# Normalised graph convolution layer and masked eight-head attention layer with residuals

A Trainium2 kernel in Tile, and a series of changes to it. Each change is traced through the code, then its result is given.

The kernel processes 128 graphs in 32 groups of four, in 33 software-pipelined blocks, with a full block cut into the parts W, Q, K, V and Y of seven steps. The dense projections use a two-level Winograd scheme on TensorE, accumulate in six fixed PSUM banks, and are read out by VectorE and ScalarE while GPSIMD takes part of the operand sums, the bias additions and the softmax scaling. Attention weights live in four fixed SBUF tiles `att_buf[0]` to `att_buf[3]`; each is scored, exponentiated, normalised and transposed in place before `attend` reads it. The `plan` dictionary places most small calls at a step such as `Q3` or `Q3b`, and calls in one list run in the order in which `at` added them. Program order under `tc.manual_schedule` and the semaphores derived from tile accesses order the engines.

## The inputs

The reference program's inputs, by name, type and shape:

~~~text
x: float32 [128, 128, 512]
adj: float32 [128, 128]
L0_gnn_weight: float32 [512, 512]
L0_gnn_bias: float32 [512]
L1_gnn_Wq: float32 [512, 512]
L1_gnn_bq: float32 [512]
L1_gnn_Wk: float32 [512, 512]
L1_gnn_bk: float32 [512]
L1_gnn_Wv: float32 [512, 512]
L1_gnn_bv: float32 [512]
L1_gnn_Wo: float32 [512, 512]
L1_gnn_bo: float32 [512]
~~~

## The kernel

This version passes the check below.

~~~python
from contextlib import ExitStack
import concourse.bass as bass
import concourse.tile as tile
from concourse import mybir
from concourse.masks import make_identity
from concourse._compat import with_exitstack
F32 = mybir.dt.float32
AF = mybir.ActivationFunctionType
ALU = mybir.AluOpType
AX = mybir.AxisListType
EPS = 1e-5
NEG = 1e9
A11, A12, S1, A22, S2, S3, S4 = range(7)
W11, T1, W21, T2, W22, T3, T4 = range(7)
P1, P5, P2, P6, P3, P7, P4 = PRODUCTS = (
    (A11, W11),
    (S1, T1),
    (A12, W21),
    (S2, T2),
    (S4, W22),
    (S3, T3),
    (A22, T4),
)
LEFT_AT = {A11: 0, A12: 4, S1: 11, A22: 18, S2: 25, S3: 29, S4: 33}
RIGHT_AT = {W11: 0, T1: 4, W21: 11, T2: 18, W22: 22, T3: 29, T4: 33}
SLOTS = 40
WINOGRAD_LEFT = ((4, 0, 1, True), (1, 1, 3, False), (5, 1, 0, True), (6, 2, 5, True))
WINOGRAD_RIGHT = ((4, 3, 1, True), (1, 1, 0, True), (5, 3, 1, True), (6, 2, 5, True))
PHASES = (((0, 0, 0), (3, 6, 1), (2, 2, 2), (1, 1, 3)), ((6, 3, 3), (5, 5, 0)), ((4, 4, 0),))
FIRST_LEFT = ((4, 0, 3, False), (5, 2, 3, True), (6, 1, 0, True), (2, 0, 2, False), (1, 1, 3, False))
FIRST_RIGHT = ((4, 0, 3, False), (5, 1, 3, True), (6, 2, 0, True), (1, 0, 1, False), (2, 2, 3, False))
SEVEN = ((3, 6, 0, 0), (0, 5, 0, 1), (2, 3, 0, 2), (1, 0, 0, 3), (4, 4, 1, 0), (5, 2, 1, 1), (6, 1, 1, 2))
def twice(t, at, n):
    return t[:, at[0] + n : at[1] + n + 1 : at[1] - at[0], :]
def combine_one(engine, t, at, step):
    out, x, y, minus = step
    engine.tensor_tensor(twice(t, at, out), twice(t, at, x), twice(t, at, y), ALU.subtract if minus else ALU.add)
def combine_within(engine, t, at, steps):
    for step in steps:
        combine_one(engine, t, at, step)
@with_exitstack
def kernel_body(
    ctx: ExitStack,
    tc: tile.TileContext,
    x: bass.AP,
    adj: bass.AP,
    w0: bass.AP,
    b0: bass.AP,
    wq: bass.AP,
    bq: bass.AP,
    wk: bass.AP,
    bk: bass.AP,
    wv: bass.AP,
    bv: bass.AP,
    wo: bass.AP,
    bo: bass.AP,
    out: bass.AP,
):
    nc = tc.nc
    B, N, D = x.shape
    P = 128
    H = 8
    HD = D // H
    NC = D // P
    GB = 4
    NG = B // GB
    SCALE = HD ** -0.5
    const = ctx.enter_context(tc.tile_pool(name="const", bufs=1))
    wp = ctx.enter_context(tc.tile_pool(name="wp", bufs=1))
    dp = ctx.enter_context(tc.tile_pool(name="dp", bufs=1, space=bass.MemoryType.DRAM))
    xp = ctx.enter_context(tc.tile_pool(name="xp", bufs=8))
    hp = ctx.enter_context(tc.tile_pool(name="hp", bufs=2))
    op = ctx.enter_context(tc.tile_pool(name="op", bufs=1))
    qp = ctx.enter_context(tc.tile_pool(name="qp", bufs=1))
    ap = ctx.enter_context(tc.tile_pool(name="ap", bufs=1))
    sp = ctx.enter_context(tc.tile_pool(name="sp", bufs=6))
    ps_c = ctx.enter_context(tc.tile_pool(name="ps_c", bufs=1, space=bass.MemoryType.PSUM))
    ps_t = ctx.enter_context(tc.tile_pool(name="ps_t", bufs=2, space=bass.MemoryType.PSUM))
    def small_bank(name):
        return ps_t.tile([P, 512], F32, tag="bank", name=name)
    bank = {k: ps_c.tile([P, 512], F32, tag=f"bank_{k}", name=f"bank_{k}") for k in ("a0", "a1", "d0", "d1", "b", "c")}
    turn = [0]
    att_buf = [ap.tile([P, H, P], F32, tag=f"att{b}", name=f"att{b}") for b in range(GB)]
    adj_sb, an = (att_buf[2][:, i, :] for i in range(2))
    ones = const.tile([P, P], F32, name="ones")
    bias_part = const.tile([P, 2, 256], F32, name="bias_part")
    nc.sync.dma_start(adj_sb, adj)
    xts = {}
    def load_x(g, halves=(0, 1)):
        for half in halves:
            t = xts[g, half] = xp.tile([P, 2, D], F32, tag="xt", name=f"xt_{g}_{half}")
            b = g * GB + 2 * half
            nc.sync.dma_start(t, x[b : b + 2].rearrange("b n f -> n b f"))
    w_sb, w_dram = {}, {}
    w_buf = [wp.tile([P, SLOTS, P], F32, tag=f"w{i}", name=f"w{i}") for i in range(3)]
    class Weight:
        def __init__(self, t):
            self.t = t
        def blocks(self, k):
            return self.t[:, RIGHT_AT[k] : RIGHT_AT[k] + 4, :].rearrange("p (c r) f -> p c (r f)", c=2)
        def slot(self, k, n):
            return self.t[:, RIGHT_AT[k] + n, :]
    def blocks_in_dram(w):
        return w.rearrange("(k c p) (o f) -> k o p c f", p=P, c=2, f=256)
    def load_w(name, w, t):
        w_sb[name] = Weight(t)
        for k, row, column in ((W11, 0, 0), (W21, 1, 0), (T1, 0, 1), (W22, 1, 1)):
            nc.sync.dma_start(w_sb[name].blocks(k), blocks_in_dram(w)[row, column])
    def keep_w(name):
        w_dram[name] = dp.tile([P, SLOTS, P], F32, tag=f"w_{name}", name=f"wd_{name}")
        nc.sync.dma_start(w_dram[name], w_sb[name].t)
    reloads = []
    def next_buffer():
        reloads.append(None)
        return w_buf[(len(reloads) - 1) % 3]
    def reload_w(name):
        w_sb[name] = Weight(next_buffer())
        nc.sync.dma_start(w_sb[name].t, w_dram[name])
    def load_b(name, b):
        t = const.tile([P, D], F32, name=f"b_{name}")
        nc.sync.dma_start(t, b.partition_broadcast(P))
        return t
    xts[0, 0] = xp.tile([P, 2, D], F32, tag="xt", name="xt_0_0")
    for b in range(2):
        nc.sync.dma_start(xts[0, 0][:, b, :], x[b])
    load_w("0", w0, w_buf[0])
    load_x(0, (1,))
    b0_bc = load_b("0", b0)
    load_x(1)
    load_w("q", wq, w_buf[1])
    bqk = const.tile([P, 2, NC], F32, name="bqk")
    with nc.allow_non_contiguous_dma(reason="two bias vectors, once"):
        nc.sync.dma_start(bqk[:, 0, :], bq.rearrange("(c p) -> p c", p=P))
        nc.sync.dma_start(bqk[:, 1, :], bk.rearrange("(c p) -> p c", p=P))
    load_w("k", wk, w_buf[2])
    bo_bc = load_b("o", bo)
    bv_c = const.tile([P, NC], F32, name="bv_c")
    with nc.allow_non_contiguous_dma(reason="one bias vector, once"):
        nc.sync.dma_start(bv_c, bv.rearrange("(c p) -> p c", p=P))
    load_x(2)
    ident = const.tile([P, P], F32, name="ident")
    mhalf = const.tile([P, 2], F32, name="mhalf")
    ant = const.tile([P, N], F32, name="ant")
    msk = const.tile([P, N], F32, name="msk")
    warm = const.tile([P, 1], F32, name="warm")
    def constants():
        nc.vector.memset(mhalf, -0.5)
        nc.vector.memset(ones, 1.0)
        nc.scalar.activation(warm, mhalf[:, 0:1], AF.Exp)
        make_identity(nc, ident)
        deg = const.tile([P, 1], F32, name="deg")
        nc.vector.tensor_reduce(deg, adj_sb, AX.X, ALU.add)
        degc = const.tile([P, 1], F32, name="degc")
        nc.vector.tensor_scalar(degc, deg, 1.1754944e-38, None, ALU.max)
        dis = const.tile([P, 1], F32, name="dis")
        nc.gpsimd.tensor_tensor(dis, degc, mhalf[:, 0:1], ALU.pow)
        pos = const.tile([P, 1], F32, name="pos")
        nc.vector.tensor_scalar(pos, deg, 0.0, None, ALU.is_gt)
        nc.vector.tensor_scalar(msk, adj_sb, 1.0, NEG, ALU.subtract, ALU.mult)
        ln1(0, 0, (0,))
        ln1(0, 0, (1,))
        disz = const.tile([P, 1], F32, name="disz")
        nc.vector.tensor_tensor(disz, dis, pos, ALU.mult)
        nc.vector.tensor_scalar(an, adj_sb, disz, None, ALU.mult)
        gcn_norm(0, 0)
        gcn_norm(0, 1)
        spin(9)
        pt_an = small_bank("pt_an")
        nc.tensor.transpose(pt_an[:, :N], an, ident)
        nc.vector.tensor_scalar(ant, pt_an[:, :N], disz, None, ALU.mult)
    def combine_w(name, engine, steps=(0, 1, 2, 3)):
        t = w_sb[name].blocks
        for k in steps:
            out, x, y, f = (
                (T3, W22, T1, ALU.subtract),
                (T2, T3, W11, ALU.add),
                (T4, W21, T2, ALU.subtract),
                (T1, T1, W11, ALU.subtract),
            )[k]
            engine.tensor_tensor(t(out), t(x), t(y), f)
    INNER = [((T1, W22), step) for step in FIRST_RIGHT[:3]]
    INNER += [((W21, T4), WINOGRAD_RIGHT[0])]
    INNER += [((T1, W22), step) for step in FIRST_RIGHT[3:]]
    INNER += [((W21, T4), step) for step in WINOGRAD_RIGHT[1:]]
    def combine_inner(name, engine, steps=range(9)):
        for k in steps:
            pair, step = INNER[k]
            combine_one(engine, w_sb[name].t, tuple(RIGHT_AT[b] for b in pair), step)
    wo_rows = []
    def load_wo():
        for y in range(2):
            t = xp.tile([P, 2, D], F32, tag="xt", name=f"wo_{y}")
            nc.sync.dma_start(t, wo[y * 256 : (y + 1) * 256].rearrange("(c p) f -> p c f", p=P))
            wo_rows.extend((t[:, 0], t[:, 1]))
    def output_bias_part(c):
        part = bias_part.rearrange("p y f -> p (y f)")
        if c == 0:
            nc.vector.tensor_scalar(part, wo_rows[0], bv_c[:, 0:1], None, ALU.mult)
        else:
            nc.vector.scalar_tensor_tensor(part, wo_rows[c], bv_c[:, c : c + 1], part, ALU.mult, ALU.add)
    def output_bias():
        pb = small_bank("pb")
        nc.tensor.matmul(pb, ones, bias_part.rearrange("p y f -> p (y f)"), start=True, stop=True)
        nc.vector.tensor_tensor(bo_bc, pb, bo_bc, ALU.add)
    third = att_buf[3][:, 0:NC].rearrange("p c f -> p (c f)")
    class Norm:
        def __init__(self, src, name):
            self.src = src
            self.st = sp.tile([P, 2, 6], F32, tag="st", name=f"st_{name}")
            self.mv = sp.tile([P, 2, 2], F32, tag="mv", name=f"mv_{name}")
            self.ve = sp.tile([P, 2], F32, tag="ve", name=f"ve_{name}")
            self.rs = sp.tile([P, 2], F32, tag="rs", name=f"rs_{name}")
            self.nb = sp.tile([P, 2], F32, tag="nb", name=f"nb_{name}")
        def scale(self, js):
            c = slice(js[0], js[-1] + 1)
            for j in js:
                nc.vector.bn_stats(self.st[:, j, :], self.src[:, j, :])
                nc.vector.bn_aggr(self.mv[:, j, :], self.st[:, j, :])
            nc.vector.tensor_scalar(self.ve[:, c], self.mv[:, c, 1], EPS, None, ALU.add)
            nc.gpsimd.tensor_tensor(self.rs[:, c], self.ve[:, c], mhalf[:, c], ALU.pow)
            for j in js:
                nc.gpsimd.tensor_scalar(
                    self.nb[:, j : j + 1], self.mv[:, j, 0:1], self.rs[:, j : j + 1], -1.0, ALU.mult, ALU.mult
                )
    def normalised(src, j, norm, name, start=False):
        rs, nb = norm.rs, norm.nb
        if start:
            h = third
        else:
            h = hp.tile([P, D], F32, tag="h", name=name)
        nc.scalar.activation(h, src[:, j, :], AF.Relu, bias=nb[:, j : j + 1], scale=rs[:, j : j + 1])
        return h
    def add_bias(t, bias):
        nc.gpsimd.tensor_tensor(t, t, bias.unsqueeze(1).to_broadcast([P, t.shape[1], D]), ALU.add)
    class Operands:
        def __init__(self, name):
            self.t = op.tile([P, SLOTS, P], F32, tag=name, name=name)
        def blocks(self, i):
            return self.t[:, LEFT_AT[i] : LEFT_AT[i] + 4, :].rearrange("p (c j) n -> p c j n", c=2)
        def slot(self, i, n):
            return self.t[:, LEFT_AT[i] + n, :]
        def blocks_of(self, b):
            half, j = divmod(b, 2)
            x, y = ((A11, A12), (S1, A22))[half]
            step = LEFT_AT[y] - LEFT_AT[x]
            t = self.t[:, LEFT_AT[x] : LEFT_AT[x] + 2 * step, :].rearrange("p (y s) n -> p y s n", y=2)
            return t[:, :, j : j + 3 : 2, :]
        def combine(self, engine, inner=True, then=None, within=None):
            t, then, within = self.blocks, then or engine, within or engine
            engine.tensor_tensor(t(S3), t(A11), t(S1), ALU.subtract)
            engine.tensor_tensor(t(S1), t(S1), t(A22), ALU.add)
            then.tensor_tensor(t(S2), t(S1), t(A11), ALU.subtract)
            then.tensor_tensor(t(S4), t(A12), t(S2), ALU.subtract)
            if inner:
                combine_within(within, self.t, (LEFT_AT[S1], LEFT_AT[S4]), FIRST_LEFT)
                combine_within(within, self.t, (LEFT_AT[A12], LEFT_AT[A22]), WINOGRAD_LEFT)
    op_mix, op_norm, op_att = (Operands(f"op_{k}") for k in "aho")
    tail = []
    class Projection:
        def __init__(self, a, w, region, weights_stay, first=None, inner=True, whole=None):
            self.a, self.w, self.region, self.stay, self.first = a, w, region, weights_stay, first
            self.inner, self.whole = inner, whole if inner else None
        def matmul(self, out, left, right, start):
            lhsT, rhs = (right, left) if self.stay else (left, right)
            nc.tensor.matmul(out, lhsT, rhs, start=start, stop=True, skip_group_check=True)
        def product(self, out, product, fresh):
            i, k = product
            out = out.rearrange("p (r f) -> p r f", r=2)
            left, right = self.left.blocks(i), self.right.blocks(k)
            for c in range(2):
                for r in range(2):
                    start = fresh and c == 0 and r == 0
                    if self.stay:
                        self.matmul(out[:, r], left[:, c], right[:, c, r * P : (r + 1) * P], start)
                    else:
                        self.matmul(out[:, r], left[:, c, r, :], right[:, c, :], start)
        def seven(self, product, fresh):
            i, k = product
            for x, y, b, place in SEVEN:
                self.matmul(
                    bank[f"d{b}"][:, place * P : (place + 1) * P],
                    self.left.slot(i, x),
                    self.right.slot(k, y),
                    fresh and place == 0,
                )
        def phase(self, out, product, n):
            i, k = product
            for m, (x, y, place) in enumerate(PHASES[n]):
                self.matmul(
                    out[:, place * P : (place + 1) * P],
                    self.left.slot(i, x),
                    self.right.slot(k, y),
                    n == 0 and m == 0,
                )
        def cut(self, half, y):
            t = self.region(half, y)
            return t.rearrange("p r (j f) -> p j r f" if self.stay else "p j (r f) -> p j r f", f=P)
        def add(self, dst, src, f=ALU.add):
            nc.vector.tensor_tensor(dst, dst, src, f)
        @staticmethod
        def diagonal(dst):
            d0, d1 = dst[:, 0, 0, :], dst[:, 1, 1, :]
            return bass.AP(d0.tensor, d0.offset, [d0.ap[0], [d1.offset - d0.offset, 2], d0.ap[-1]])
        def read(self, half, y, src):
            t = self.region(half, y)
            nc.vector.tensor_tensor(t, src.rearrange("p (r f) -> p r f", r=2), t, ALU.add)
        def read_first(self, half, y, src):
            if self.first is None:
                self.read(half, y, src)
            else:
                self.first(self.region(half, y), src.rearrange("p (r f) -> p r f", r=2), y)
        def read_seven(self, half, y, part, first=False):
            dst = self.cut(half, y)
            diagonal = self.diagonal(dst)
            m = [bank[f"d{b}"].rearrange("p (s f) -> p s f", f=P) for b in range(2)]
            columns = m[0][:, 0:2].unsqueeze(2).to_broadcast([P, 2, 2, P])
            if part == 1:
                self.add(dst[:, 1, 0], m[0][:, 3])
                self.add(diagonal, m[1][:, 1:3])
                self.add(dst[:, 0, 1], m[0][:, 2])
                self.add(diagonal, m[0][:, 2:4], ALU.subtract)
                return
            if first and self.first is not None:
                self.first(dst.rearrange("p j r f -> p r j f"), columns, y)
            else:
                self.add(dst.rearrange("p j r f -> p r j f"), columns)
            self.add(diagonal, m[1][:, 0:1].to_broadcast([P, 2, P]))
        def read_phase(self, half, y, src, n):
            dst, m = self.cut(half, y), src.rearrange("p (s f) -> p s f", f=P)
            if n == 0:
                self.add(dst[:, :, 0], m[:, 0:2])
                self.add(self.diagonal(dst), m[:, 2:4])
            elif n == 1:
                self.add(dst[:, 0, 1], m[:, 3])
                self.add(dst[:, 0, 1], m[:, 0])
            else:
                self.add(dst[:, 1], m[:, 0:1].to_broadcast([P, 2, P]))
        def step(self, n):
            a, inner = bank[f"a{turn[0]}"], self.inner
            t, m = self.region(1, 0), bank["c"]
            left = tail.pop(0) if n in (1, 2) and tail else None
            if left:
                left[0]()
            if n == 0:
                self.left, self.right = self.a(), w_sb[self.w]
                self.product(a, P1, True)
                self.read_first(0, 0, a)
            elif n == 1:
                if inner:
                    self.seven(P5, True)
                else:
                    self.product(bank["d0"], P5, True)
            elif n == 2:
                if inner:
                    self.phase(bank["b"], P2, 0)
                else:
                    self.product(bank["b"], P2, True)
            elif n == 3:
                self.product(a, P6, False)
                self.read_first(0, 1, a)
            elif n == 4:
                if inner:
                    self.phase(bank["b"], P2, 1)
                    self.seven(P3, False)
                    self.read_phase(0, 0, bank["b"], 1)
                else:
                    self.product(bank["d0"], P3, False)
            elif n == 5 and self.whole:
                self.phase(m, P4, 0)
                self.product(a, P7, False)
                self.whole(t[:, 0, :], m[:, : 2 * P], 0)
                self.whole(t[:, 1, P:], m[:, 3 * P :], 1)
                self.add(t[:, 0, :P], m[:, 2 * P : 3 * P])
                self.add(t[:, 0, :], a[:, : 2 * P])
                self.add(t[:, 1, P:], a[:, 3 * P :])
                turn[0] = 1 - turn[0]
            elif n == 5:
                self.product(a, P7, False)
                reads = [lambda: self.read_first(1, 0, a), lambda: self.read(1, 1, a)]
                for f in reads if self.stay else reads[::-1]:
                    f()
                turn[0] = 1 - turn[0]
            elif self.whole:
                self.phase(m, P4, 1)
                self.phase(bank["b"], P2, 2)
                self.whole(t[:, 1, :P], m[:, 3 * P :], 1)
                self.add(t[:, 1, :P], m[:, :P])
                self.read_phase(0, 0, bank["b"], 2)
                a = bank[f"a{1 - turn[0]}"]
                self.add(t[:, 1, :P], a[:, 2 * P : 3 * P])
                self.read(1, 1, a)
            elif inner:
                self.phase(bank["b"], P2, 2)
                self.phase(bank["c"], P4, 0)
                self.read_phase(0, 0, bank["b"], 2)
                self.read_phase(1, 0, bank["c"], 0)
                for k in (1, 2):
                    tail.append(
                        (
                            lambda k=k: self.phase(bank["c"], P4, k),
                            lambda k=k: self.read_phase(1, 0, bank["c"], k),
                        )
                    )
            else:
                self.product(bank["c"], P4, True)
                self.read(1, 0, bank["c"])
            if left:
                left[1]()
            if n == 2:
                if inner:
                    self.read_phase(0, 0, bank["b"], 0)
                else:
                    self.read(0, 0, bank["b"])
        def rest(self, n):
            inner = self.inner
            if n == 1:
                if inner:
                    self.read_seven(1, 1, 0, True)
                else:
                    self.read_first(1, 1, bank["d0"])
            elif n == 2 and inner:
                self.read_seven(1, 1, 1)
            elif n == 4:
                if inner:
                    self.read_seven(0, 1, 0)
                    self.read_seven(0, 1, 1)
                else:
                    self.read(0, 1, bank["d0"])
        def last(self):
            self.phase(bank["c"], P4, 2)
            self.read_phase(1, 0, bank["c"], 2)
        def steps(self):
            steps = [[lambda n=n: self.step(n), lambda n=n: self.rest(n)] for n in range(7)]
            if self.whole:
                steps[6].append(self.last)
            return steps
    scale1, op_a, op_h, op_o = {}, {}, {}, {}
    hs = {}
    def ln1(g, half, js=(0, 1)):
        if (g, half) not in scale1:
            scale1[g, half] = Norm(xts[g, half], f"1_{g}_{half}")
        scale1[g, half].scale(js)
    def gcn_norm(g, b):
        half, j = divmod(b, 2)
        hs[g, b] = normalised(xts[g, half], j, scale1[g, half], f"h_{g}_{b}", g == 1 and b == 2)
    def gcn_mix(g, b):
        if b == 0:
            op_a[g] = op_att if g == 1 else op_mix
        h = hs.pop((g, b))
        pa = small_bank(f"pa_{g}_{b}")
        for c in range(NC):
            nc.tensor.matmul(pa[:, c * P : (c + 1) * P], h[:, c * P : (c + 1) * P], ant, start=True, stop=True)
        src = pa.rearrange("p (y c n) -> p y c n", y=2, c=2)
        if g == 1 and b < 2:
            nc.vector.tensor_copy(op_a[g].blocks_of(b), src)
        else:
            nc.scalar.copy(op_a[g].blocks_of(b), src)
    def gcn_operands(g):
        op_a[g].combine(nc.vector if g < 3 else nc.gpsimd, g > 1, within=nc.gpsimd)
    def gcn_residual(g, half, js=(0, 1)):
        add_bias(xts[g, half][:, js[0] : js[-1] + 1, :], b0_bc)
    def residual_projection(g, a, w, inner):
        def region(half, y):
            return xts[g, half][:, :, y * 256 : (y + 1) * 256]
        return Projection(a, w, region, False, None, inner).steps()
    def gcn_weight(g):
        return residual_projection(g, lambda: op_a[g], "0", g > 1)
    def gcn_weight_plain(b):
        half, j = divmod(b, 2)
        w = w_sb["0"].blocks
        out = bank[("d0", "d1", "b", "c")[b]]
        for y, rows in enumerate(((w(W11), w(W21)), (w(T1), w(W22)))):
            for c in range(NC):
                block = ((A11, A12), (S1, A22))[half][c // 2]
                nc.tensor.matmul(
                    out[:, y * 256 : (y + 1) * 256],
                    op_a[0].slot(block, 2 * (c % 2) + j),
                    rows[c // 2][:, c % 2, :],
                    start=(c == 0),
                    stop=(c == NC - 1),
                )
        t = xts[0, half][:, j, :]
        nc.vector.tensor_tensor(t, out, t, ALU.add)
    def spin(n):
        for _ in range(n):
            nc.tensor.matmul(bank["a1"][:, :P], ones, ones, start=True, stop=True)
    scale2 = {}
    def ln2(g, half, js=(0, 1)):
        if (g, half) not in scale2:
            scale2[g, half] = Norm(xts[g, half], f"2_{g}_{half}")
        scale2[g, half].scale(js)
    def norm_h(g, b):
        half, j = divmod(b, 2)
        hs[g, b] = normalised(xts[g, half], j, scale2[g, half], f"h2_{g}_{b}", g == 0 and b == 2)
    def transpose_h(g, b):
        if b == 0:
            op_h[g] = op_norm
        h2 = hs.pop((g, b))
        pt = small_bank(f"pt_{g}_{b}")
        for c in range(NC):
            nc.tensor.transpose(pt[:, c * P : (c + 1) * P], h2[:, c * P : (c + 1) * P], ident)
        nc.scalar.copy(op_h[g].blocks_of(b), pt.rearrange("p (y c n) -> p y c n", y=2, c=2))
    def attention_operands(g):
        op_h[g].combine(nc.vector if g < 2 else nc.gpsimd, g > 0, within=nc.gpsimd)
    def attention_residual(g, half):
        add_bias(xts[g, half], bo_bc)
    qs, ks, vs = {}, {}, {}
    def qk(g, i):
        nm, store = (("q", qs), ("k", ks))[i]
        def region(half, y):
            if g not in store:
                store[g] = qp.tile([P, NC, GB * P], F32, tag=nm, name=f"{nm}_{g}")
            return store[g][:, 2 * y : 2 * y + 2, half * 256 : (half + 1) * 256]
        def first(dst, src, y):
            for r in range(2):
                oc = 2 * y + r
                nc.scalar.activation(dst[:, r], src[:, r], AF.Identity, bias=bqk[:, i, oc : oc + 1], scale=1.0)
        def part(dst, src, r):
            nc.scalar.activation(dst, src, AF.Identity, bias=bqk[:, i, r : r + 1], scale=1.0)
        return Projection(lambda: op_h[g], nm, region, True, first, g > 0, part if i == 1 else None).steps()
    def values(g):
        def region(half, y):
            if g not in vs:
                vs[g] = qp.tile([P, GB, D], F32, tag="v", name=f"v_{g}")
            return vs[g][:, 2 * half : 2 * half + 2, y * 256 : (y + 1) * 256]
        def first(dst, src, y):
            nc.scalar.copy(dst, src)
        return Projection(lambda: op_h[g], "v", region, False, first, g > 0).steps()
    maxima, sums = {}, {}
    def scores(g, b):
        cols = slice(b * P, (b + 1) * P)
        if b == 3:
            pair = [small_bank(f"pss_{g}_{b}_{p}") for p in range(2)]
        else:
            pair = [bank[k] for k in (("b", f"a{1 - turn[0]}") if b == 1 else ("d0", "d1"))]
        pss = [t.rearrange("q (c k) -> q c k", c=NC) for t in pair]
        for c in range(NC):
            for p in range(2):
                rows = slice(p * HD, (p + 1) * HD)
                nc.tensor.matmul(pss[p][:, c, :], qs[g][rows, c, cols], ks[g][rows, c, cols], start=True, stop=True)
        for p in range(2):
            dst = att_buf[b][:, p * NC : (p + 1) * NC, :]
            if masked_apart(g, b):
                nc.scalar.activation(dst, pss[p], AF.Copy, scale=SCALE)
            else:
                mask = msk.unsqueeze(1).to_broadcast([P, NC, P])
                nc.vector.scalar_tensor_tensor(dst, pss[p], SCALE, mask, ALU.mult, ALU.add)
    def masked_apart(g, b):
        return b == 3 and g < NG - 1
    def add_mask(g, b):
        att = att_buf[b]
        nc.gpsimd.tensor_tensor(att, att, msk.unsqueeze(1).to_broadcast([P, H, P]), ALU.add)
    def row_max(g, b):
        nmx = maxima[g, b] = sp.tile([P, H], F32, tag="nmx", name=f"nmx_{g}_{b}")
        nc.vector.tensor_reduce(nmx, att_buf[b], AX.X, ALU.max, negate=True)
    def exponentials(g, b, first, last):
        att, nmx = att_buf[b], maxima[g, b]
        if first == 0:
            sums[g, b] = sp.tile([P, H], F32, tag="sm", name=f"sm_{g}_{b}")
        sm = sums[g, b]
        for h in range(first, last):
            nc.scalar.activation(
                att[:, h, :], att[:, h, :], AF.Exp, bias=nmx[:, h : h + 1], scale=1.0, accum_out=sm[:, h : h + 1]
            )
    def softmax_end(g, b):
        att = att_buf[b]
        rsm = sp.tile([P, H], F32, tag="rsm", name=f"rsm_{g}_{b}")
        nc.vector.reciprocal(rsm, sums.pop((g, b)))
        nc.gpsimd.tensor_tensor(att, att, rsm.unsqueeze(2).to_broadcast([P, H, P]), ALU.mult)
    def transpose_att(g, b):
        att = att_buf[b]
        for p in range(2):
            pt = small_bank(f"paT_{g}_{b}_{p}")
            for c in range(NC):
                nc.tensor.transpose(pt[:, c * P : (c + 1) * P], att[:, p * NC + c, :], ident)
            dst = att[:, p * NC : (p + 1) * NC, :].rearrange("k c q -> k (c q)")
            nc.scalar.copy(dst, pt)
    def attend(g, b):
        if b == 0:
            op_o[g] = op_mix if g == NG - 1 else op_att
        aT = att_buf[b]
        if b == 2 or b == 3:
            po = small_bank(f"po_{g}_{b}")
        else:
            po = bank["b" if b == 0 else f"a{1 - turn[0]}"]
        for c in range(NC):
            for p in range(2):
                h = 2 * c + p
                nc.tensor.matmul(
                    po[p * HD : (p + 1) * HD, c * P : (c + 1) * P],
                    vs[g][:, b, h * HD : (h + 1) * HD],
                    aT[:, p * NC + c, :],
                    start=True,
                    stop=True,
                )
        nc.scalar.copy(op_o[g].blocks_of(b), po.rearrange("p (y c n) -> p y c n", y=2, c=2))
    def output_operands(g):
        op_o[g].combine(nc.vector if g == NG - 1 else nc.gpsimd, g < NG - 1, nc.gpsimd)
    def attention_out(g):
        inner = g < NG - 1
        return residual_projection(g, lambda: op_o[g], "o" if inner else "o last", inner)
    def store_half(g, half, cols=slice(0, D)):
        b = g * GB + 2 * half
        nc.sync.dma_start(out[b : b + 2].rearrange("b n f -> n b f")[:, :, cols], xts[g, half][:, :, cols])
    plan = {}
    def at(slot, place, f, *args):
        plan.setdefault((slot, place), []).append((f, *args))
    for t in range(-1, NG + 1):
        last = t == NG - 1
        if 0 <= t - 1 < NG - 1:
            g = t - 1
            at(t, "Q0b", row_max, g, 2)
            at(t, "Q2", exponentials, g, 2, 0, H // 2)
            at(t, "Q3", exponentials, g, 2, H // 2, H)
            at(t, "Q3b", softmax_end, g, 2)
            at(t, "K0b", row_max, g, 3)
            at(t, "K2", exponentials, g, 3, 0, H // 2)
            at(t, "K3", exponentials, g, 3, H // 2, H)
            at(t, "K3" if last else "K0", transpose_att, g, 2)
            at(t, "K4", softmax_end, g, 3)
            at(t, "K6b", transpose_att, g, 3)
            for b in range(GB):
                at(t, "V0", attend, g, b)
        if t == 0:
            at(0, "Q0b", ln2, 1, 0)
            at(0, "Q1b", ln2, 1, 1)
            at(0, "K6", norm_h, 1, 0)
            at(0, "K6", norm_h, 1, 1)
            at(1, "W0", transpose_h, 1, 0)
            at(1, "W0", norm_h, 1, 2)
            at(1, "W1", transpose_h, 1, 1)
            at(1, "W1", norm_h, 1, 3)
            at(1, "W2", transpose_h, 1, 2)
            at(1, "W3", transpose_h, 1, 3)
            at(1, "W3", attention_operands, 1)
            at(1, "W4", transpose_att, 0, 0)
            at(1, "Q4", transpose_att, 0, 1)
            at(2, "W6", attention_residual, 1, 0)
            at(2, "W6", attention_residual, 1, 1)
        elif 1 <= t + 1 < NG and t >= 0:
            g = t + 1
            at(t, "V0", ln2, g, 0)
            at(t, "V0", ln2, g, 1)
            at(t, "V5b", norm_h, g, 0)
            at(t, "V6", norm_h, g, 1)
            at(t, "Y1", transpose_h, g, 0)
            at(t, "Y1", norm_h, g, 2)
            at(t, "Y2", transpose_h, g, 1)
            at(t, "Y2", norm_h, g, 3)
            at(t, "Y3", transpose_h, g, 2)
            at(t, "Y4", transpose_h, g, 3)
            at(t, "Y5", attention_operands, g)
            at(t + 1, "W6", attention_residual, g, 0)
            at(t + 1, "W6", attention_residual, g, 1)
        if 1 < t <= NG:
            at(t, "Y3" if t == NG else "Q3" if last else "W3", store_half, t - 2, 1)
        if 3 <= t + 2 < NG:
            at(t, "W0", load_x, t + 2, (0,))
            at(t, "W4" if t > 1 else "W0", load_x, t + 2, (1,))
        if 2 <= t + 2 < NG:
            g = t + 2
            at(t, "Q3b", ln1, g, 0)
            at(t, "Q6b", ln1, g, 1)
            places = (("Q6b", "K1"), ("K0b", "K2"), ("K1b", "K3"), ("K2b", "K5"))
            for b, (norm, mix) in enumerate(places):
                at(t, norm, gcn_norm, g, b)
                at(t, mix, gcn_mix, g, b)
            at(t, "K5" if t > 0 else "V1b", gcn_operands, g)
            at(t, "Y1" if t > 0 else "K3", gcn_residual, g, 0)
            at(t, "Y2" if t > 0 else "K3", gcn_residual, g, 1)
        if 0 <= t < NG:
            g = t
            for b in (0, 1, 3, 2):
                at(t, "V0", scores, g, b)
            if t > 0:
                at(t, "V0", output_operands, t - 1)
            at(t, "V3b", row_max, g, 0)
            at(t, "V3b", exponentials, g, 0, 0, H // 2)
            at(t, "V4b", exponentials, g, 0, H // 2, H)
            at(t, "V6", softmax_end, g, 0)
            if last:
                at(t, "V5b", row_max, g, 1)
                at(t, "V5b", exponentials, g, 1, 0, H // 2)
                at(t, "V6", exponentials, g, 1, H // 2, H)
                at(t, "Y1b", softmax_end, g, 1)
                at(t, "Y2", transpose_att, g, 0)
                at(t, "Y4", transpose_att, g, 1)
            else:
                if t > 0:
                    at(t, "Y3b", row_max, g, 1)
                    at(t, "Y4", exponentials, g, 1, 0, H // 2)
                    at(t, "Y5b", exponentials, g, 1, H // 2, H)
                    at(t + 1, "W0", softmax_end, g, 1)
                    at(t, "Y6", transpose_att, g, 0)
                    at(t + 1, "K0" if t + 1 == NG - 1 else "Q1" if t > 1 else "Q2", transpose_att, g, 1)
                else:
                    at(t, "V4b", row_max, g, 1)
                    at(t, "V5b", exponentials, g, 1, 0, H // 2)
                    at(t, "V6", exponentials, g, 1, H // 2, H)
                    at(t + 1, "W3b", softmax_end, g, 1)
                at(*((t, "Y4") if t > 0 else (1, "W6")), add_mask, g, 3)
        if last:
            g = t
            at(t, "Y0", row_max, g, 2)
            at(t + 1, "W0", combine_w, "o last", nc.gpsimd)
            at(t, "Y1", exponentials, g, 2, 0, H)
            at(t, "Y1b", row_max, g, 3)
            at(t, "Y2b", softmax_end, g, 2)
            at(t, "Y3", exponentials, g, 3, 0, H)
            at(t, "Y4b", softmax_end, g, 3)
            at(t, "Y6", transpose_att, g, 2)
            at(t + 1, "W0", transpose_att, g, 3)
            for b in range(GB):
                at(t + 1, "W0", attend, g, b)
            at(t + 1, "W0", output_operands, g)
            at(t + 1, "Y4", store_half, g, 0, slice(0, 256))
            at(t + 1, "Y5", store_half, g, 0, slice(256, 512))
            at(t + 1, "Y6", store_half, g, 1, slice(256, 512))
    uses = ["v", "o"]
    for t in range(2, NG + 1):
        uses += ["0"] if t + 1 < NG else []
        uses += ["q", "k", "v"] if t < NG else []
        uses += ["o" if t < NG else "o last"]
    uses = iter(uses)
    def prefetch():
        for name in uses:
            if name == "o last":
                load_w(name, wo, next_buffer())
            else:
                reload_w(name)
            return
    def block(t, kind, g, dense_of):
        dense = dense_of(g) if 0 <= g < NG else None
        for n in range(7):
            for place, part in ((f"{kind}{n}", 0), (f"{kind}{n}b", 1), (f"{kind}{n}c", 2)):
                for f, *args in plan.get((t, place), ()):
                    f(*args)
                if dense is not None and part < len(dense[n]):
                    if n == 3 and part == 0 and t > 0 and (t, kind) != (1, "W"):
                        prefetch()
                    dense[n][part]()
    def prologue():
        constants()
        spin(5)
        gcn_mix(0, 0)
        gcn_mix(0, 1)
        ln1(0, 1)
        combine_w("0", nc.vector, (0, 1, 2))
        gcn_residual(0, 0, (0,))
        gcn_norm(0, 2)
        gcn_weight_plain(0)
        gcn_residual(0, 0, (1,))
        gcn_mix(0, 2)
        gcn_norm(0, 3)
        ln1(1, 0)
        ln1(1, 1)
        gcn_weight_plain(1)
        gcn_residual(0, 1)
        gcn_mix(0, 3)
        gcn_norm(1, 0)
        gcn_norm(1, 1)
        gcn_weight_plain(2)
        gcn_mix(1, 0)
        gcn_norm(1, 2)
        gcn_mix(1, 1)
        gcn_norm(1, 3)
        for b in (2, 3):
            gcn_mix(1, b)
        for half in range(2):
            gcn_residual(1, half)
        ln2(0, 0)
        gcn_operands(1)
        gcn_weight_plain(3)
        combine_w("0", nc.vector, (3,))
        ln2(0, 1)
        for n, product in enumerate(gcn_weight(1)):
            if n == 1:
                norm_h(0, 0)
                norm_h(0, 1)
            elif n == 2:
                transpose_h(0, 0)
                norm_h(0, 2)
            elif n == 3:
                transpose_h(0, 1)
                norm_h(0, 3)
                combine_w("q", nc.gpsimd)
            elif n == 4:
                transpose_h(0, 2)
            elif n == 5:
                transpose_h(0, 3)
                attention_operands(0)
            product[0]()
            product[1]()
        load_w("v", wv, op_att.t)
        load_wo()
        for n in range(4):
            at(0, f"Q{n}b", combine_w, "k", nc.vector, (n,))
            at(0, f"K{n}b", combine_w, "v", nc.vector, (n,))
            at(0, f"K{n + 2}", output_bias_part, n)
        at(0, "Q0", combine_inner, "0", nc.gpsimd)
        at(0, "Q2", keep_w, "0")
        at(0, "K0", combine_inner, "q", nc.gpsimd)
        at(0, "K2", keep_w, "q")
        at(1, "W0", combine_inner, "v", nc.gpsimd)
        at(1, "W2", keep_w, "v")
        at(1, "W3", load_w, "o", wo, op_att.t)
        at(0, "V0", combine_inner, "k", nc.gpsimd)
        at(0, "V2", keep_w, "k")
        at(1, "Q3b", combine_w, "o", nc.gpsimd)
        at(1, "K0", combine_inner, "o", nc.gpsimd)
        at(1, "K0", keep_w, "o")
        at(1, "W5", output_bias)
        at(1, "K1", attention_residual, 0, 0)
        at(1, "K5", attention_residual, 0, 1)
    with tc.manual_schedule(
        engines={
            mybir.EngineType.PE,
            mybir.EngineType.DVE,
            mybir.EngineType.Activation,
            mybir.EngineType.Pool,
            mybir.EngineType.SP,
        }
    ):
        prologue()
        for t in range(NG + 1):
            if t > 0:
                block(t, "W", t + 1, gcn_weight)
            if t < NG:
                block(t, "Q", t, lambda g: qk(g, 0))
                block(t, "K", t, lambda g: qk(g, 1))
                block(t, "V", t, values)
            block(t, "Y", t - 1, attention_out)
            if 0 < t < NG:
                store_half(t - 1, 0)
            elif t == NG:
                store_half(t - 1, 1, slice(0, 256))
_INS = [
    "x",
    "adj",
    "L0_gnn_weight",
    "L0_gnn_bias",
    "L1_gnn_Wq",
    "L1_gnn_bq",
    "L1_gnn_Wk",
    "L1_gnn_bk",
    "L1_gnn_Wv",
    "L1_gnn_bv",
    "L1_gnn_Wo",
    "L1_gnn_bo",
]
_OUTS = [((128, 128, 512), "float32")]
def kernel(**inputs):
    import numpy as _np
    import concourse.bacc as _bacc
    import concourse.tile as _tile
    from concourse import mybir as _mybir
    from concourse.bass_utils import run_bass_kernel_spmd as _run
    nc = _bacc.Bacc("TRN2", target_bir_lowering=False, num_devices=1)
    arrays, args = {}, []
    for name in _INS:
        a = _np.ascontiguousarray(inputs[name])
        arrays[f"in_{name}_dram"] = a
        args.append(nc.dram_tensor(f"in_{name}_dram", a.shape, _mybir.dt.from_np(a.dtype), kind="ExternalInput").ap())
    for i, (shape, dtype) in enumerate(_OUTS):
        dt = _mybir.dt.from_np(_np.dtype(dtype))
        args.append(nc.dram_tensor(f"out_{i}_dram", shape, dt, kind="ExternalOutput").ap())
    with _tile.TileContext(nc) as tc:
        kernel_body(tc, *args)
    r = _run(nc, [arrays], core_ids=[0])
    got = tuple(r.results[0][f"out_{i}_dram"] for i in range(len(_OUTS)))
    return got[0]
~~~

## The check

Each version is built for the chip and then run in the instruction-level simulator with its race detector on. The run must end, and the outputs must be finite and agree with the reference within bounds. A version can fail by a data race (a PSUM bank conflict among them), a semaphore race, a deadlock, NaN or inf, wrong values, a read of memory that it has not written, or a refusal by the build. The simulator fills memory that was never written with NaN and refuses most reads of bytes that still belong to an earlier tile. Tile gives a tile its slot at its first write; tiles of one tag take their slots in the order in which the code first writes them, while other ready work may be reordered; a deadlock over slots is found when the kernel is built.

## Change 1, to the kernel above

~~~diff
--- before.py
+++ after.py
@@ -193,14 +193,14 @@
             nc.sync.dma_start(t, wo[y * 256 : (y + 1) * 256].rearrange("(c p) f -> p c f", p=P))
             wo_rows.extend((t[:, 0], t[:, 1]))
     def output_bias_part(c):
-        part = bias_part.rearrange("p y f -> p (y f)")
+        part = bias_part
         if c == 0:
             nc.vector.tensor_scalar(part, wo_rows[0], bv_c[:, 0:1], None, ALU.mult)
         else:
             nc.vector.scalar_tensor_tensor(part, wo_rows[c], bv_c[:, c : c + 1], part, ALU.mult, ALU.add)
     def output_bias():
         pb = small_bank("pb")
-        nc.tensor.matmul(pb, ones, bias_part.rearrange("p y f -> p (y f)"), start=True, stop=True)
+        nc.tensor.matmul(pb, ones, bias_part, start=True, stop=True)
         nc.vector.tensor_tensor(bo_bc, pb, bo_bc, ALU.add)
     third = att_buf[3][:, 0:NC].rearrange("p c f -> p (c f)")
     class Norm:
@@ -361,16 +361,21 @@
             elif n == 4:
                 if inner:
                     self.phase(bank["b"], P2, 1)
+                    if self.whole:
+                        self.phase(m, P4, 0)
                     self.seven(P3, False)
                     self.read_phase(0, 0, bank["b"], 1)
+                    if self.whole:
+                        self.whole(t[:, 0, :], m[:, : 2 * P], 0)
+                        self.whole(t[:, 1, P:], m[:, 3 * P :], 1)
+                        self.add(t[:, 0, :P], m[:, 2 * P : 3 * P])
                 else:
                     self.product(bank["d0"], P3, False)
             elif n == 5 and self.whole:
-                self.phase(m, P4, 0)
+                self.phase(m, P4, 1)
                 self.product(a, P7, False)
-                self.whole(t[:, 0, :], m[:, : 2 * P], 0)
-                self.whole(t[:, 1, P:], m[:, 3 * P :], 1)
-                self.add(t[:, 0, :P], m[:, 2 * P : 3 * P])
+                self.whole(t[:, 1, :P], m[:, 3 * P :], 1)
+                self.add(t[:, 1, :P], m[:, :P])
                 self.add(t[:, 0, :], a[:, : 2 * P])
                 self.add(t[:, 1, P:], a[:, 3 * P :])
                 turn[0] = 1 - turn[0]
@@ -381,14 +386,13 @@
                     f()
                 turn[0] = 1 - turn[0]
             elif self.whole:
-                self.phase(m, P4, 1)
                 self.phase(bank["b"], P2, 2)
-                self.whole(t[:, 1, :P], m[:, 3 * P :], 1)
-                self.add(t[:, 1, :P], m[:, :P])
+                self.phase(m, P4, 2)
                 self.read_phase(0, 0, bank["b"], 2)
                 a = bank[f"a{1 - turn[0]}"]
                 self.add(t[:, 1, :P], a[:, 2 * P : 3 * P])
                 self.read(1, 1, a)
+                self.read_phase(1, 0, m, 2)
             elif inner:
                 self.phase(bank["b"], P2, 2)
                 self.phase(bank["c"], P4, 0)
@@ -665,7 +669,7 @@
             for b, (norm, mix) in enumerate(places):
                 at(t, norm, gcn_norm, g, b)
                 at(t, mix, gcn_mix, g, b)
-            at(t, "K5" if t > 0 else "V1b", gcn_operands, g)
+            at(t, "K2" if t > 0 else "V1b", gcn_operands, g)
             at(t, "Y1" if t > 0 else "K3", gcn_residual, g, 0)
             at(t, "Y2" if t > 0 else "K3", gcn_residual, g, 1)
         if 0 <= t < NG:
@@ -674,7 +678,7 @@
                 at(t, "V0", scores, g, b)
             if t > 0:
                 at(t, "V0", output_operands, t - 1)
-            at(t, "V3b", row_max, g, 0)
+            at(t, "V1b", row_max, g, 0)
             at(t, "V3b", exponentials, g, 0, 0, H // 2)
             at(t, "V4b", exponentials, g, 0, H // 2, H)
             at(t, "V6", softmax_end, g, 0)
@@ -687,12 +691,10 @@
                 at(t, "Y4", transpose_att, g, 1)
             else:
                 if t > 0:
-                    at(t, "Y3b", row_max, g, 1)
-                    at(t, "Y4", exponentials, g, 1, 0, H // 2)
-                    at(t, "Y5b", exponentials, g, 1, H // 2, H)
-                    at(t + 1, "W0", softmax_end, g, 1)
-                    at(t, "Y6", transpose_att, g, 0)
-                    at(t + 1, "K0" if t + 1 == NG - 1 else "Q1" if t > 1 else "Q2", transpose_att, g, 1)
+                    at(t, "V4b", row_max, g, 1)
+                    at(t, "Y1", exponentials, g, 1, 0, H // 2)
+                    at(t, "Y2", exponentials, g, 1, H // 2, H)
+                    at(t, "Y4", softmax_end, g, 1)
                 else:
                     at(t, "V4b", row_max, g, 1)
                     at(t, "V5b", exponentials, g, 1, 0, H // 2)
~~~

The change starts the P4 phases of the key projection one step earlier, moves several row_max, exponentials, softmax_end and gcn_operands calls, deletes two transpose_att lines of att_buf[0] and att_buf[1], and passes bias_part unflattened. Two things are to be checked: whether bias_part agrees in shape with wo_rows and pb wherever they meet, and whether att_buf[0] and att_buf[1] of every group are transposed when attend reads them.

`bias_part` is a [P, 2, 256] tile, while `wo_rows[c]` and `pb` are [P, 512]. Both sides count 512 values per partition, and the tile's two free dimensions are contiguous, so the walks pair the same elements. `product` already pairs a two-dimensional `left[:, c]` with a flat `out[:, r]`. This place holds.

`transpose_att` on buffers 0 and 1 remains for group 0 (W4 and Q4 of block 1) and for the last group (Y2 and Y4). The pair under `if t > 0:` is deleted and nothing replaces it. In groups 1 to 30 `attend` therefore reads `aT[:, p * NC + c, :]` with queries on the partitions, where the rows of `vs[g]` are keys. The first two graphs of each of these groups are summed over the wrong axis.

Two more faults exist. `gcn_operands` at K2 combines before `gcn_mix` at K3 and K5, from group 3 on. `steps[6].append(self.last)` stays, so phase 2 of P4 is run and read twice, in the keys of `b == 3`. In the order of the output, batches 4 and 5 are the first wrong ones, ahead of batch 7 and batch 12.

Verdict: it gives wrong values.

Result: the version gave wrong values.

~~~text
output 0 (128, 128, 512): relative error 8.670e-01 (under 2e-2 is asked for); farthest at (12, 0, 356): 22.943735122680664 for 2.987246513366699
~~~

## Change 2, to the kernel above

~~~diff
--- before.py
+++ after.py
@@ -5,6 +5,7 @@
 from concourse.masks import make_identity
 from concourse._compat import with_exitstack
 F32 = mybir.dt.float32
+U16 = mybir.dt.uint16
 AF = mybir.ActivationFunctionType
 ALU = mybir.AluOpType
 AX = mybir.AxisListType
@@ -81,9 +82,10 @@
     bank = {k: ps_c.tile([P, 512], F32, tag=f"bank_{k}", name=f"bank_{k}") for k in ("a0", "a1", "d0", "d1", "b", "c")}
     turn = [0]
     att_buf = [ap.tile([P, H, P], F32, tag=f"att{b}", name=f"att{b}") for b in range(GB)]
+    planes = ap.tile([P, H * P], F32, tag="planes", name="planes")
+    planes_dram = [dp.tile([P, 2, H * P], U16, tag=f"planes_{b}", name=f"planes_{b}") for b in range(GB)]
     adj_sb, an = (att_buf[2][:, i, :] for i in range(2))
-    ones = const.tile([P, P], F32, name="ones")
-    bias_part = const.tile([P, 2, 256], F32, name="bias_part")
+    bias_part, ones = planes[:, 0:D], planes[:, D : D + P]
     nc.sync.dma_start(adj_sb, adj)
     xts = {}
     def load_x(g, halves=(0, 1)):
@@ -193,14 +195,14 @@
             nc.sync.dma_start(t, wo[y * 256 : (y + 1) * 256].rearrange("(c p) f -> p c f", p=P))
             wo_rows.extend((t[:, 0], t[:, 1]))
     def output_bias_part(c):
-        part = bias_part.rearrange("p y f -> p (y f)")
+        part = bias_part
         if c == 0:
             nc.vector.tensor_scalar(part, wo_rows[0], bv_c[:, 0:1], None, ALU.mult)
         else:
             nc.vector.scalar_tensor_tensor(part, wo_rows[c], bv_c[:, c : c + 1], part, ALU.mult, ALU.add)
     def output_bias():
         pb = small_bank("pb")
-        nc.tensor.matmul(pb, ones, bias_part.rearrange("p y f -> p (y f)"), start=True, stop=True)
+        nc.tensor.matmul(pb, ones, bias_part, start=True, stop=True)
         nc.vector.tensor_tensor(bo_bc, pb, bo_bc, ALU.add)
     third = att_buf[3][:, 0:NC].rearrange("p c f -> p (c f)")
     class Norm:
@@ -567,6 +569,13 @@
         rsm = sp.tile([P, H], F32, tag="rsm", name=f"rsm_{g}_{b}")
         nc.vector.reciprocal(rsm, sums.pop((g, b)))
         nc.gpsimd.tensor_tensor(att, att, rsm.unsqueeze(2).to_broadcast([P, H, P]), ALU.mult)
+    def split_att(g, b):
+        halves = att_buf[b].bitcast(U16).rearrange("q h (k z) -> q z (h k)", z=2)
+        two = planes.bitcast(U16).rearrange("q (z j) -> q z j", z=2)
+        nc.scalar.copy(two, halves)
+        nc.sync.dma_start(planes_dram[b], two)
+    def turn_att(g, b):
+        nc.sync.dma_start_transpose(out=att_buf[b].bitcast(U16), in_=planes_dram[b].rearrange("q z j -> (q z) j"))
     def transpose_att(g, b):
         att = att_buf[b]
         for p in range(2):
@@ -609,16 +618,30 @@
         last = t == NG - 1
         if 0 <= t - 1 < NG - 1:
             g = t - 1
-            at(t, "Q0b", row_max, g, 2)
-            at(t, "Q2", exponentials, g, 2, 0, H // 2)
-            at(t, "Q3", exponentials, g, 2, H // 2, H)
-            at(t, "Q3b", softmax_end, g, 2)
-            at(t, "K0b", row_max, g, 3)
-            at(t, "K2", exponentials, g, 3, 0, H // 2)
-            at(t, "K3", exponentials, g, 3, H // 2, H)
-            at(t, "K3" if last else "K0", transpose_att, g, 2)
-            at(t, "K4", softmax_end, g, 3)
-            at(t, "K6b", transpose_att, g, 3)
+            if last:
+                at(t, "Q0b", row_max, g, 2)
+                at(t, "Q2", exponentials, g, 2, 0, H // 2)
+                at(t, "Q3", exponentials, g, 2, H // 2, H)
+                at(t, "Q3b", softmax_end, g, 2)
+                at(t, "K0b", row_max, g, 3)
+                at(t, "K2", exponentials, g, 3, 0, H // 2)
+                at(t, "K3", exponentials, g, 3, H // 2, H)
+                at(t, "K3", transpose_att, g, 2)
+                at(t, "K4", softmax_end, g, 3)
+                at(t, "K6b", transpose_att, g, 3)
+            else:
+                at(t, "W2b", row_max, g, 2)
+                at(t, "W4", exponentials, g, 2, 0, H // 2)
+                at(t, "W5", exponentials, g, 2, H // 2, H)
+                at(t, "W6", softmax_end, g, 2)
+                at(t, "Q1b", split_att, g, 2)
+                at(t, "Q4", turn_att, g, 2)
+                at(t, "Q0b", row_max, g, 3)
+                at(t, "Q2", exponentials, g, 3, 0, H // 2)
+                at(t, "Q3", exponentials, g, 3, H // 2, H)
+                at(t, "Q4", softmax_end, g, 3)
+                at(t, "Q6b", split_att, g, 3)
+                at(t, "K2", turn_att, g, 3)
             for b in range(GB):
                 at(t, "V0", attend, g, b)
         if t == 0:
@@ -633,8 +656,6 @@
             at(1, "W2", transpose_h, 1, 2)
             at(1, "W3", transpose_h, 1, 3)
             at(1, "W3", attention_operands, 1)
-            at(1, "W4", transpose_att, 0, 0)
-            at(1, "Q4", transpose_att, 0, 1)
             at(2, "W6", attention_residual, 1, 0)
             at(2, "W6", attention_residual, 1, 1)
         elif 1 <= t + 1 < NG and t >= 0:
@@ -691,13 +712,18 @@
                     at(t, "Y4", exponentials, g, 1, 0, H // 2)
                     at(t, "Y5b", exponentials, g, 1, H // 2, H)
                     at(t + 1, "W0", softmax_end, g, 1)
-                    at(t, "Y6", transpose_att, g, 0)
-                    at(t + 1, "K0" if t + 1 == NG - 1 else "Q1" if t > 1 else "Q2", transpose_att, g, 1)
+                    if t + 1 == NG - 1:
+                        at(t + 1, "K0", transpose_att, g, 1)
                 else:
                     at(t, "V4b", row_max, g, 1)
                     at(t, "V5b", exponentials, g, 1, 0, H // 2)
                     at(t, "V6", exponentials, g, 1, H // 2, H)
-                    at(t + 1, "W3b", softmax_end, g, 1)
+                    at(t + 1, "W1b", softmax_end, g, 1)
+                at(t, "Y2b", split_att, g, 0)
+                at(t, "Y6", turn_att, g, 0)
+                if t + 1 < NG - 1:
+                    at(t + 1, "W3b", split_att, g, 1)
+                    at(t + 1, "Q0", turn_att, g, 1)
                 at(*((t, "Y4") if t > 0 else (1, "W6")), add_mask, g, 3)
         if last:
             g = t
@@ -809,7 +835,7 @@
         at(1, "Q3b", combine_w, "o", nc.gpsimd)
         at(1, "K0", combine_inner, "o", nc.gpsimd)
         at(1, "K0", keep_w, "o")
-        at(1, "W5", output_bias)
+        at(0, "V1", output_bias)
         at(1, "K1", attention_residual, 0, 0)
         at(1, "K5", attention_residual, 0, 1)
     with tc.manual_schedule(
~~~

The change transposes most attention weights by DMA, through split_att and turn_att, keeps transpose_att near the last groups, and places bias_part and ones inside planes. Two things are to be checked: whether each att_buf of every group is transposed exactly once between softmax_end and attend, and whether output_bias and spin have finished reading bias_part and ones before split_att overwrites planes.

Buffer 0 of groups 0 to 30 is normalised at V6, split at Y2b and turned at Y6. Buffer 1 of groups 0 to 29 is normalised in the next block at W1b or W0, split at W3b and turned at Q0. Buffers 2 and 3 of those groups run W6, Q1b, Q4 and Q4, Q6b, K2. Group 30 uses `transpose_att` for its buffers 1, 2 and 3 at K0, K3 and K6b, and group 31 for all four. The other old calls are deleted, so each buffer is transposed once before `attend`. The ScalarE copy keeps the halves, and `"q z j -> (q z) j"` rejoins them.

`spin` runs only in the prologue. `output_bias_part` writes `planes` at K2 to K5 of block 0, and `output_bias` reads both views at V1. The first `split_att` is at Y2b, and its write to the shared tile waits for that matmul. Every DMA transpose is issued from `nc.sync`; the Trainium skill, "DMA: Bandwidth & Descriptors", asks for a wait between two transposes when they come from different streams.

Verdict: it passes the check.

Result: the version passed the check.

## Change 3, on top of change 2

~~~diff
--- before.py
+++ after.py
@@ -656,6 +656,8 @@
             at(1, "W2", transpose_h, 1, 2)
             at(1, "W3", transpose_h, 1, 3)
             at(1, "W3", attention_operands, 1)
+            at(1, "W4", transpose_att, 0, 0)
+            at(1, "Q4", transpose_att, 0, 1)
             at(2, "W6", attention_residual, 1, 0)
             at(2, "W6", attention_residual, 1, 1)
         elif 1 <= t + 1 < NG and t >= 0:
~~~

The change schedules transpose_att for group 0 on att_buf[0] at W4 and on att_buf[1] at Q4 of block 1, beside the existing split_att and turn_att calls. Two things are to be checked: whether att_buf[0] of group 0 holds its transposed weights when attend reads it, and whether att_buf[1] of group 0 does after the calls at W3b, Q0 and Q4.

In the version it starts from, `att_buf[0]` of group 0 is normalised at V6 of block 0, copied out by `split_att` at Y2b and rewritten by `turn_att` at Y6. From there on, keys lie on its partitions. The added `at(1, "W4", transpose_att, 0, 0)` sends each of the eight head slices through `nc.tensor.transpose`, and `nc.scalar.copy` puts the result back into the same slice. Queries are on the partitions again, and no later call touches the buffer before `attend` at V0 of block 1.

`att_buf[1]` of group 0 is normalised at W1b of block 1, split at W3b and turned at Q0. The added call at Q4 comes after that DMA write and transposes the buffer in place, so it too returns to its original orientation.

`attend` contracts `vs[g][:, b, ...]`, whose rows are keys, with `aT[:, p * NC + c, :]`, whose rows are now queries. The tiles are fully written and ordered, so nothing is refused; batches 0 and 1 get wrong attention outputs.

Verdict: it gives wrong values.

Result: the version gave wrong values.

~~~text
output 0 (128, 128, 512): relative error 7.971e-02 (under 2e-2 is asked for); farthest at (1, 6, 165): 6.7292680740356445 for -0.25785449147224426
~~~

## Change 4, on top of change 2

~~~diff
--- before.py
+++ after.py
@@ -712,8 +712,8 @@
                     at(t, "Y4", exponentials, g, 1, 0, H // 2)
                     at(t, "Y5b", exponentials, g, 1, H // 2, H)
                     at(t + 1, "W0", softmax_end, g, 1)
-                    if t + 1 == NG - 1:
-                        at(t + 1, "K0", transpose_att, g, 1)
+                    at(t, "Y6", transpose_att, g, 0)
+                    at(t + 1, "K0" if t + 1 == NG - 1 else "Q1" if t > 1 else "Q2", transpose_att, g, 1)
                 else:
                     at(t, "V4b", row_max, g, 1)
                     at(t, "V5b", exponentials, g, 1, 0, H // 2)
~~~

The change schedules transpose_att on att_buf[0] at Y6 and on att_buf[1] in the next block for every middle group, beside the existing split_att and turn_att calls. Two things are to be checked: whether att_buf[0] holds its transposed weights after both calls at Y6, and whether att_buf[1] holds its transposed weights when attend reads it, for every middle group.

`split_att` for buffer 0 runs at Y2b and stores the untransposed weights in `planes_dram[0]`. In the list for Y6, `transpose_att` is added first, inside `if t > 0:`, and `turn_att` follows it. `turn_att` does not read the buffer: it rewrites all of `att_buf[0]` from the copy taken at Y2b. Whatever `transpose_att` left there is replaced by one correct transpose, so this place holds.

For buffer 1 the order is the other way round. `softmax_end` is at W0 of the next block, `split_att` at W3b, and `turn_att` at Q0 leaves keys on the partitions. The added `transpose_att` then runs at Q2 for group 1 and at Q1 for groups 2 to 29, in place, and puts queries back on the partitions. Group 30 is spared, because its split and turn are not scheduled and K0 is its only transpose.

At V0 `attend` multiplies `vs[g]`, with keys as rows, by an untransposed `aT`. The second graph of each of groups 1 to 29 gets wrong attention outputs.

Verdict: it gives wrong values.

Result: the version gave wrong values.

~~~text
output 0 (128, 128, 512): relative error 3.038e-01 (under 2e-2 is asked for); farthest at (73, 7, 114): -11.091997146606445 for -1.9038221836090088
~~~

## Change 5, to the kernel above

~~~diff
--- before.py
+++ after.py
@@ -5,6 +5,7 @@
 from concourse.masks import make_identity
 from concourse._compat import with_exitstack
 F32 = mybir.dt.float32
+U16 = mybir.dt.uint16
 AF = mybir.ActivationFunctionType
 ALU = mybir.AluOpType
 AX = mybir.AxisListType
@@ -81,9 +82,10 @@
     bank = {k: ps_c.tile([P, 512], F32, tag=f"bank_{k}", name=f"bank_{k}") for k in ("a0", "a1", "d0", "d1", "b", "c")}
     turn = [0]
     att_buf = [ap.tile([P, H, P], F32, tag=f"att{b}", name=f"att{b}") for b in range(GB)]
+    planes = ap.tile([P, H * P], F32, tag="planes", name="planes")
+    planes_dram = [dp.tile([P, 2, H * P], U16, tag=f"planes_{b}", name=f"planes_{b}") for b in range(GB)]
     adj_sb, an = (att_buf[2][:, i, :] for i in range(2))
-    ones = const.tile([P, P], F32, name="ones")
-    bias_part = const.tile([P, 2, 256], F32, name="bias_part")
+    bias_part, ones = planes[:, 0:D], planes[:, D : D + P]
     nc.sync.dma_start(adj_sb, adj)
     xts = {}
     def load_x(g, halves=(0, 1)):
@@ -193,14 +195,14 @@
             nc.sync.dma_start(t, wo[y * 256 : (y + 1) * 256].rearrange("(c p) f -> p c f", p=P))
             wo_rows.extend((t[:, 0], t[:, 1]))
     def output_bias_part(c):
-        part = bias_part.rearrange("p y f -> p (y f)")
+        part = bias_part
         if c == 0:
             nc.vector.tensor_scalar(part, wo_rows[0], bv_c[:, 0:1], None, ALU.mult)
         else:
             nc.vector.scalar_tensor_tensor(part, wo_rows[c], bv_c[:, c : c + 1], part, ALU.mult, ALU.add)
     def output_bias():
         pb = small_bank("pb")
-        nc.tensor.matmul(pb, ones, bias_part.rearrange("p y f -> p (y f)"), start=True, stop=True)
+        nc.tensor.matmul(pb, ones, bias_part, start=True, stop=True)
         nc.vector.tensor_tensor(bo_bc, pb, bo_bc, ALU.add)
     third = att_buf[3][:, 0:NC].rearrange("p c f -> p (c f)")
     class Norm:
@@ -567,6 +569,13 @@
         rsm = sp.tile([P, H], F32, tag="rsm", name=f"rsm_{g}_{b}")
         nc.vector.reciprocal(rsm, sums.pop((g, b)))
         nc.gpsimd.tensor_tensor(att, att, rsm.unsqueeze(2).to_broadcast([P, H, P]), ALU.mult)
+    def split_att(g, b):
+        halves = att_buf[b].bitcast(U16).rearrange("q h (k z) -> q z (h k)", z=2)
+        two = planes.bitcast(U16).rearrange("q (z j) -> q z j", z=2)
+        nc.scalar.copy(two, halves)
+        nc.sync.dma_start(planes_dram[b], two)
+    def turn_att(g, b):
+        nc.sync.dma_start_transpose(out=att_buf[b].bitcast(U16), in_=planes_dram[b].rearrange("q z j -> (q z) j"))
     def transpose_att(g, b):
         att = att_buf[b]
         for p in range(2):
@@ -650,8 +659,8 @@
             at(t, "Y3", transpose_h, g, 2)
             at(t, "Y4", transpose_h, g, 3)
             at(t, "Y5", attention_operands, g)
-            at(t + 1, "W6", attention_residual, g, 0)
-            at(t + 1, "W6", attention_residual, g, 1)
+            at(t + 1, "Q3", attention_residual, g, 0)
+            at(t + 1, "Q4", attention_residual, g, 1)
         if 1 < t <= NG:
             at(t, "Y3" if t == NG else "Q3" if last else "W3", store_half, t - 2, 1)
         if 3 <= t + 2 < NG:
@@ -659,13 +668,13 @@
             at(t, "W4" if t > 1 else "W0", load_x, t + 2, (1,))
         if 2 <= t + 2 < NG:
             g = t + 2
-            at(t, "Q3b", ln1, g, 0)
-            at(t, "Q6b", ln1, g, 1)
-            places = (("Q6b", "K1"), ("K0b", "K2"), ("K1b", "K3"), ("K2b", "K5"))
+            at(t, "Q0b", ln1, g, 0)
+            at(t, "Q2b", ln1, g, 1)
+            places = (("Q1b", "Q3"), ("Q2", "Q4"), ("Q4b", "Q6"), ("Q5", "K1"))
             for b, (norm, mix) in enumerate(places):
                 at(t, norm, gcn_norm, g, b)
                 at(t, mix, gcn_mix, g, b)
-            at(t, "K5" if t > 0 else "V1b", gcn_operands, g)
+            at(t, "K1" if t > 0 else "V1b", gcn_operands, g)
             at(t, "Y1" if t > 0 else "K3", gcn_residual, g, 0)
             at(t, "Y2" if t > 0 else "K3", gcn_residual, g, 1)
         if 0 <= t < NG:
@@ -687,18 +696,18 @@
                 at(t, "Y4", transpose_att, g, 1)
             else:
                 if t > 0:
-                    at(t, "Y3b", row_max, g, 1)
-                    at(t, "Y4", exponentials, g, 1, 0, H // 2)
-                    at(t, "Y5b", exponentials, g, 1, H // 2, H)
-                    at(t + 1, "W0", softmax_end, g, 1)
-                    at(t, "Y6", transpose_att, g, 0)
-                    at(t + 1, "K0" if t + 1 == NG - 1 else "Q1" if t > 1 else "Q2", transpose_att, g, 1)
+                    at(t, "V6b", row_max, g, 1)
+                    at(t, "Y1", exponentials, g, 1, 0, H // 2)
+                    at(t, "Y2", exponentials, g, 1, H // 2, H)
+                    at(t, "Y4", softmax_end, g, 1)
                 else:
                     at(t, "V4b", row_max, g, 1)
                     at(t, "V5b", exponentials, g, 1, 0, H // 2)
                     at(t, "V6", exponentials, g, 1, H // 2, H)
-                    at(t + 1, "W3b", softmax_end, g, 1)
-                at(*((t, "Y4") if t > 0 else (1, "W6")), add_mask, g, 3)
+                    at(t + 1, "W1b", softmax_end, g, 1)
+                at(t, "Y3b", split_att, g, 0)
+                at(t, "Y6", turn_att, g, 0)
+                at(*((t, "Y3") if t > 0 else (1, "W0")), add_mask, g, 3)
         if last:
             g = t
             at(t, "Y0", row_max, g, 2)
@@ -809,7 +818,7 @@
         at(1, "Q3b", combine_w, "o", nc.gpsimd)
         at(1, "K0", combine_inner, "o", nc.gpsimd)
         at(1, "K0", keep_w, "o")
-        at(1, "W5", output_bias)
+        at(0, "V1", output_bias)
         at(1, "K1", attention_residual, 0, 0)
         at(1, "K5", attention_residual, 0, 1)
     with tc.manual_schedule(
~~~

The change sends att_buf[0] through a DMA transpose, split_att and turn_att, places bias_part and ones inside planes, and moves softmax and GCN calls earlier and attention_residual calls later. Two things are to be checked: whether att_buf[0] of group 0 is transposed exactly once before attend, and whether att_buf[1] of every later group is transposed between its softmax_end and attend.

Group 0's buffer 0 is normalised at V6 of block 0, split at Y3b and turned at Y6. The line `at(1, "W4", transpose_att, 0, 0)` is still in the kernel, so block 1 transposes it a second time in place. `attend` at V0 then finds queries on the partitions instead of keys, and batch 0 is wrong.

For groups 1 to 30 the new lines give buffer 1 `row_max` at V6b, exponentials at Y1 and Y2 and `softmax_end` at Y4. Both old `transpose_att` lines under `if t > 0:` are deleted. The only added `split_att` and `turn_att` calls name buffer 0, and the remaining Q4 call names group 0. Nothing transposes `att_buf[1]` in these 30 groups.

`attend` uses `aT[:, p * NC + c, :]` as the moving operand against `vs[g]`, whose rows are keys, so it sums over queries. Group 0's error is met first, at V0 of block 1; from block 2 on, the second graph of every group from 1 to 30 is wrong as well.

Verdict: it gives wrong values.

Result: the version gave wrong values.

~~~text
output 0 (128, 128, 512): relative error 3.141e-01 (under 2e-2 is asked for); farthest at (73, 7, 114): -11.091997146606445 for -1.9038221836090088
~~~
